# A change to a kernel

A Trainium2 kernel in raw Bass. Each change is traced through the code before it is run; then its result is given, and at the end why.

## The inputs

From the reference program:

~~~python
kernel_name = 'mk_cond_seq_d1_seqx_r4_557c2a'
_drawn_inputs = setup_inputs
def setup_inputs(seed: int=0):
    np.random.seed(seed)
    _w = jnp.asarray
    def _rec_inputs():
        import jax
        import jax.numpy as jnp
        _rk = jax.random.key(seed)
        x = -1.528e-05 + 0.9999 * jax.random.normal(jax.random.fold_in(_rk, 1), (64, 64, 512), jnp.float32)
        _lenS = 64 - jax.random.randint(jax.random.fold_in(_rk, 7), (64,), 0, max(1, 64 // 4) + 1, jnp.int32)
        _lenS2 = 64 - jax.random.randint(jax.random.fold_in(_rk, 8), (64,), 0, max(1, 64 // 4) + 1, jnp.int32)
        itok_B_1_2 = jax.random.randint(jax.random.fold_in(_rk, 11), (64,), 1, 3, jnp.int32)
        return (x, itok_B_1_2)
    x, itok_B_1_2 = _rec_inputs()
    def _L0_cond_setup():
        import jax, jax.numpy as jnp
        import numpy as np
        B, S, H = (8, 512, 512)
        BN = 256
        E = 3
        LN_EPS = 1e-05
        key = jax.random.key(seed)
        ks = jax.random.split(key, 8)
        stream = jax.random.randint(ks[0], (B,), 0, E, dtype=jnp.int32)
        hidden_states = jax.random.normal(ks[1], (B, S, H), dtype=jnp.float32)
        W_down = jax.random.normal(ks[2], (E, H, BN), dtype=jnp.float32) * 0.02
        b_down = jnp.zeros((E, BN), dtype=jnp.float32)
        W_up = jax.random.normal(ks[3], (E, BN, H), dtype=jnp.float32) * 0.02
        b_up = jnp.zeros((E, H), dtype=jnp.float32)
        ln_w = jnp.ones((E, H), dtype=jnp.float32)
        ln_b = jnp.zeros((E, H), dtype=jnp.float32)
        return {'stream': stream, 'hidden_states': hidden_states, 'W_down': W_down, 'b_down': b_down, 'W_up': W_up, 'b_up': b_up, 'ln_w': ln_w, 'ln_b': ln_b}
    _L0_cond_all = _L0_cond_setup()
    _L0_cond_in = {k: v for k, v in _L0_cond_all.items() if k in ('W_down', 'b_down', 'W_up', 'b_up', 'ln_w', 'ln_b')}
    del _L0_cond_all
    return {'x': x, 'itok_B_1_2': itok_B_1_2, 'L0_cond_W_down': _L0_cond_in['W_down'], 'L0_cond_b_down': _L0_cond_in['b_down'], 'L0_cond_W_up': _L0_cond_in['W_up'], 'L0_cond_b_up': _L0_cond_in['b_up'], 'L0_cond_ln_w': _L0_cond_in['ln_w'], 'L0_cond_ln_b': _L0_cond_in['ln_b']}
def setup_inputs(seed=0):
    import zlib
    import numpy as np
    out = dict(_drawn_inputs(seed))
    spreads = {'L0_cond_b_down': (0.0, 0.413),
     'L0_cond_b_up': (0.0, 0.1),
     'L0_cond_ln_w': (1.0, 0.2),
     'L0_cond_ln_b': (0.0, 0.1)}
    factors = {}
    for name, (base, spread) in spreads.items():
        noise = np.random.default_rng([zlib.crc32(name.encode()), seed]).standard_normal(out[name].shape)
        drawn = base * np.exp(spread * noise) if base else spread * noise
        out[name] = jnp.asarray(drawn.astype(out[name].dtype))
    for name, factor in factors.items():
        out[name] = (out[name] * factor).astype(out[name].dtype)
    return out
~~~

## The kernel

This version passes the check below. Parts that the changes do not touch are left out, as marked.

~~~python
from contextlib import ExitStack
import concourse.bass as bass
from concourse import mybir
F32 = mybir.dt.float32
F32R = mybir.dt.float32r
I32 = mybir.dt.int32
ALU = mybir.AluOpType
ACT = mybir.ActivationFunctionType
P = 128
LN_EPS = 1e-5
def adapter_program(nc, x, itok, w_down, b_down, w_up, b_up, ln_w, ln_b, out):
    B, S, H = x.shape
    E, _, BN = w_down.shape
    assert 2 * S == P and H % P == 0 and BN % P == 0 and B & (B - 1) == 0
    assert E == 3
    KH = H // P
    KB = BN // P
    B_ROWS = E + E * H // BN
    TILES = (B + E - 1) // 2
    SLOTS = 2 * TILES
    RANGE = 1 << (E * B - 1).bit_length()
    assert RANGE * SLOTS < 2 ** 24
    TO_EVEN = 1.5 * 2 ** 24
    LAST = TILES - 2
    FAR = 8
    DEEP = 4
    PAR = 2
    UNROLL = FAR
    STORE_A_LAG = FAR + 8
    STORE_B_LAG = 6
    YBANKS = 4
    EARLY = 3
    WARM_UPS = 8, 2, 2, 2
    with ExitStack() as ctx:
        def sb(name, shape, dt=F32):
            return ctx.enter_context(nc.sbuf_tensor(name, shape, dt))
        def ps(name, shape, dt=F32):
            return ctx.enter_context(nc.psum_tensor(name, shape, dt))
        def sem(name):
            return ctx.enter_context(nc.semaphore(name))
        ident = sb("ident", [P, P])
# ... lines 42 to 47 left out
        pick = sb("pick", [P, B_ROWS, P], F32R)
        gelu_junk = sb("gelu_junk", [P, 1])
        before = sb("before", [B, B])
        slot_row = sb("slot_row", [B, SLOTS])
        batch_col = sb("batch_col", [B, 1])
        wd = sb("wd", [P, E, KH, BN])
        wd_hi = sb("wd_hi", [P, E * KH * BN], F32R)
        wd_lo = sb("wd_lo", [P, E * KH * BN], F32R)
        wu = sb("wu", [P, E, KB, H])
        wu_hi = sb("wu_hi", [P, E * KB * H], F32R)
        wu_lo = sb("wu_lo", [P, E * KB * H], F32R)
        bd_rows = sb("bd_rows", [P, E * BN])
        bu_rows = sb("bu_rows", [P, E * H])
        lnw_rows = sb("lnw_rows", [P, E * H])
        lnb_rows = sb("lnb_rows", [P, E * H])
# ... lines 63 to 79 left out
        key_filled = sb("key_filled", [1, 1 + SLOTS], I32)
        key_f = sb("key_f", [1, 1 + SLOTS])
        slot_batch = sb("slot_batch", [1, SLOTS], I32)
        slot_batch_f = sb("slot_batch_f", [1, SLOTS])
        slot_same = sb("slot_same", [1, SLOTS])
        slot_store = sb("slot_store", [1, SLOTS], I32)
        io_table = sb("io_table", [1, 3 * (TILES + STORE_A_LAG)], I32)
        tile_expert = sb("tile_expert", [1, TILES], I32)
        up_down = sb("up_down", [1, 2 * TILES], I32)
        x_sb = sb("x_sb", [P, FAR, H])
# ... lines 90 to 104 left out
        hg_ps = [ps(f"hg_ps{i}", [P, 2 * BN]) for i in range(PAR)]
        h_ps = [hg[:, 0:BN] for hg in hg_ps]
        gT_ps = [hg[:, BN:2 * BN] for hg in hg_ps]
        y_ps = [ps(f"y_ps{i}", [P, H]) for i in range(YBANKS)]
        key_ps = hg_ps[1]
        bd_banks = [y_ps[E][:], hg_ps[0][:, 0:E * BN - H]]
        itok_in = sem("itok_in")
        wd_in = [sem(f"wd_in{e}") for e in range(E)]
# ... lines 113 to 115 left out
        lnb_in = sem("lnb_in")
        const_raw = sem("const_raw")
        const_ready = sem("const_ready")
        pick_ready = sem("pick_ready")
        ones_ready = sem("ones_ready")
        biases_clear = sem("biases_clear")
        biases_hi_ready = sem("biases_hi_ready")
        biases_lo_ready = sem("biases_lo_ready")
        sorting = sem("sorting")
        key_ready = sem("key_ready")
        slots_ready = sem("slots_ready")
        w_hi_ready = sem("w_hi_ready")
        wd_lo_ready = sem("wd_lo_ready")
        wu_lo_ready = sem("wu_lo_ready")
        x_in = [sem(f"x_in{i}") for i in range(FAR)]
        xT_ready = sem("xT_ready")
        xhi_ready = sem("xhi_ready")
        xlo_ready = sem("xlo_ready")
        h_ready = sem("h_ready")
        hb_ready = sem("hb_ready")
        g_ready = sem("g_ready")
        gT_ready = sem("gT_ready")
        ghi_ready = sem("ghi_ready")
        glo_ready = sem("glo_ready")
        y_ready = sem("y_ready")
        xb_ready = sem("xb_ready")
        spread = sem("spread")
        bd_ready = sem("bd_ready")
        bu_ready = sem("bu_ready")
        seeded = sem("seeded")
        stats_ready = sem("stats_ready")
        mv_ready = sem("mv_ready")
        var_ready = sem("var_ready")
# ... lines 149 to 153 left out
        stored = [sem(f"stored{i}") for i in range(FAR)]
        def ds(start, n):
            return bass.ds(start, n)
        def expert_of(eng, t):
            return nc.values_load(tile_expert[0:1, ds(t, 1)], engines=[eng.engine], min_val=0, max_val=E - 1,
                                  skip_runtime_bounds_check_because="the sort clamps the experts")
        def landed_count(t, c):
            return 32 * (t // FAR + 1) if isinstance(t, int) else t * (32 // FAR) + 32 - (32 // FAR) * (c % FAR)
        def tiles(eng, step, first, last):
            whole = (last + 1 - first) // UNROLL
            with eng.Fori(0, whole) as k:
                for c in range(UNROLL):
                    step(k * UNROLL + (first + c), (first + c) % UNROLL)
            for t in range(first + whole * UNROLL, last + 1):
                step(t, t % UNROLL)
        def from_tile(t, n):
            return not isinstance(t, int) or t >= n
        def exists(t):
            return not isinstance(t, int) or 0 <= t < TILES
        def rows_of(vector, rows):
            flat = vector if len(vector.shape) == 1 else vector.rearrange("e n -> (e n)")
            return flat.rearrange("(a n) -> a n", a=1).broadcast_to([rows, flat.shape[0]])
        def load_w_down(eng, e):
            eng.dma_start(wd[:, e, :, :], w_down[e].rearrange("(c p) n -> p c n", p=P)).then_inc(wd_in[e], 16)
        def load_w_up(eng, slot, e):
            eng.dma_start(wu[:, slot, :, :], w_up[ds(e, 1), :, :].rearrange("a (c p) n -> p (a c) n", p=P)).then_inc(
                wu_in[slot], 16)
        def w_down_low(eng, e):
            part = slice(e * KH * BN, (e + 1) * KH * BN)
            return eng.tensor_tensor(wd_lo[:, part], wd[:, e, :, :].rearrange("p c n -> p (c n)"),
                                     wd_hi[:, part].bitcast(F32), ALU.subtract)
        def w_up_low(eng, e):
            part = slice(e * KB * H, (e + 1) * KB * H)
            return eng.tensor_tensor(wu_lo[:, part], wu[:, e, :, :].rearrange("p c n -> p (c n)"),
                                     wu_hi[:, part].bitcast(F32), ALU.subtract)
        block = ctx.enter_context(nc.Block())
        @block.sync
        def _(sp):
            sp.wait_ge(biases_clear, 1)
            sp.wait_ge(itok_in, 16)
            sp.dma_start(biases[0:E, :], b_down).then_inc(biases_in, 16)
            sp.dma_start(biases[E:B_ROWS, :], b_up.rearrange("e (a n) -> (e a) n", n=BN)).then_inc(biases_in, 16)
            sp.wait_ge(slots_ready, 1)
            last_regs = [sp.alloc_register(f"last{i}") for i in range(2 * EARLY - 1)]
            io_regs = [sp.alloc_register(f"io{i}") for i in range(3)]
            def entries(t, first, n):
                sp.reg_load(io_regs[:n], io_table[0:1, ds(3 * t + first, n)])
                return [sp.snap(reg, min_val=0, max_val=B - 1) for reg in io_regs[:n]]
            def load(t, c, batches):
                if from_tile(t, FAR):
                    sp.wait_ge(xT_ready, t - FAR + 1)
                    sp.wait_ge(xb_ready, t - FAR + 1)
                for half in range(2):
                    batch = x[ds(batches[half], 1), :, :].rearrange("a s h -> (a s) h")
                    sp.dma_start(x_sb[half * S:(half + 1) * S, c % FAR, :], batch).then_inc(x_in[c % FAR], 16)
            def store(t, c, batch):
                if isinstance(t, int) and t >= LAST:
                    sp.wait_ge(last_ready, t - LAST + 1)
                else:
                    sp.wait_ge(res_ready, t + 1)
                sp.dma_start(out[ds(batch, 1), :, :].rearrange("a s h -> (a s) h"), res[0:S, c % FAR, :],
                             bounds_check="skip_entire_dma").then_inc(stored[c % FAR], 16)
            def entries_and_expert(t):
                sp.reg_load(io_regs, io_table[0:1, ds(3 * t, 3)])
                return ([sp.snap(reg, min_val=0, max_val=B - 1) for reg in io_regs[:2]],
                        sp.snap(io_regs[2], min_val=0, max_val=E - t))
            load(0, 0, entries(0, 0, 2))
            sp.wait_ge(slots_ready, 2)
            for t in range(1, E + 1):
                batches, e = entries_and_expert(t)
                load_w_up(sp, t - 1, e + (t - 1))
                load(t, t, batches)
            sp.dma_start(lnw_rows[:], rows_of(ln_w, P)).then_inc(lnw_in, 16)
            load(4, 4, entries(4, 0, 2))
            sp.dma_start(lnb_rows[:], rows_of(ln_b, P)).then_inc(lnb_in, 16)
            for t in range(5, STORE_A_LAG):
                load(t, t, entries(t, 0, 2))
            sp.wait_ge(slots_ready, 3)
            def body(t, c):
                batch_a, batch_b, out_a = entries(t, 0, 3)
                load(t, c, (batch_a, batch_b))
                store(t - STORE_A_LAG, c - STORE_A_LAG, out_a)
            tiles(sp, body, STORE_A_LAG, TILES - 1)
            sp.reg_load(last_regs, slot_store[0:1, SLOTS - 2 * EARLY:SLOTS - 1])
            for t in range(TILES - STORE_A_LAG, TILES - EARLY):
                store(t, t, *entries(t + STORE_A_LAG, 2, 1))
            for i in range(EARLY):
                t = TILES - EARLY + i
                store(t, t, sp.snap(last_regs[2 * i], min_val=0, max_val=B - 1))
            for i in range(FAR):
                sp.wait_ge(stored[i], 32 * len(range(i, TILES, FAR)))
        @block.gpsimd
        def _(pool):
            pool.memset(ident[:], 0.0).then_inc(const_raw, 1)
            pool.memset(before[:], 0.0).then_inc(const_raw, 1)
            pool.memset(half_neg[:], -0.5).then_inc(const_ready, 1)
            pool.iota(slot_row[:], pattern=[[1, SLOTS]], base=0, channel_multiplier=0,
                      allow_small_or_imprecise_dtypes=True).then_inc(const_ready, 1)
            pool.iota(batch_col[:], pattern=[[0, 1]], base=0, channel_multiplier=1,
                      allow_small_or_imprecise_dtypes=True).then_inc(const_ready, 1)
            pool.iota(top_row[:], pattern=[[-1, E]], base=E - 1, channel_multiplier=0).then_inc(const_ready, 1)
            pool.wait_ge(const_raw, 2)
            pool.affine_select(out=before[:], in_=before[:], compare_op=ALU.is_ge, fill=1.0, base=0,
                               pattern=[[1, B]], channel_multiplier=-1).then_inc(const_ready, 1)
            pool.affine_select(out=ident[:], in_=ident[:], compare_op=ALU.not_equal, fill=1.0, base=0,
                               pattern=[[-1, P]], channel_multiplier=1).then_inc(const_ready, 1)
            pool.wait_ge(slots_ready, 2)
            def add_bias(t, c):
                e = expert_of(pool, t)
                pool.wait_ge(x_in[c % FAR], landed_count(t, c))
                if from_tile(t, DEEP):
                    pool.wait_ge(seeded, t - DEEP + 1)
                pool.tensor_tensor(xb[:, c % DEEP, :], x_sb[:, c % FAR, :], bu_rows[:, ds(e * H, H)],
                                   ALU.add).then_inc(xb_ready, 1)
            def power(t, c):
                pool.wait_ge(var_ready, t + 1)
                pool.tensor_tensor(rstd[:, c % DEEP:c % DEEP + 1], var_eps[:, c % DEEP:c % DEEP + 1], half_neg[:],
                                   ALU.pow).then_inc(rstd_ready, 1)
            def shift(t, c):
                e = expert_of(pool, t)
                pool.wait_ge(normed_ready, t + 1)
                if from_tile(t, FAR):
                    pool.wait_ge(stored[c % FAR], landed_count(t - FAR, c))
                pool.tensor_tensor(res[:, c % FAR, :], normed[:, c % PAR, :], lnb_rows[:, ds(e * H, H)],
                                   ALU.add).then_inc(res_ready, 1)
            pool.wait_ge(bu_ready, E)
            for t in range(DEEP):
                add_bias(t, t)
            pool.wait_ge(lnb_in, 16)
            def body(t, c):
                if exists(t - 1):
                    shift(t - 1, c - 1)
                power(t, c)
                add_bias(t + DEEP, c + DEEP)
            for t in range(FAR + 1):
                body(t, t)
            tiles(pool, body, FAR + 1, TILES - 1 - DEEP)
            shift(LAST - 3, LAST - 3)
            power(LAST - 2, LAST - 2)
            power(LAST - 1, LAST - 1)
            shift(LAST - 2, LAST - 2)
            power(LAST, LAST)
            shift(LAST - 1, LAST - 1)
            power(LAST + 1, LAST + 1)
        @block.scalar
        def _(act):
# ... lines 300 to 304 left out
            def place(t):
                return nc.values_load(slot_store[0:1, ds(2 * t + 1, 1)], engines=[act.engine], min_val=0,
                                      max_val=B - 1,
                                      skip_runtime_bounds_check_because="the DMA skips what is beyond B - 1")
            def store(t, c, batch=None):
                if batch is None:
                    batch = place(t)
                if isinstance(t, int) and t >= LAST:
                    act.wait_ge(last_ready, t - LAST + 1)
                else:
                    act.wait_ge(res_ready, t + 1)
                act.dma_start(out[ds(batch, 1), :, :].rearrange("a s h -> (a s) h"), res[S:P, c % FAR, :],
                              bounds_check="skip_entire_dma").then_inc(stored[c % FAR], 16)
            def x_hi(t, c):
                act.wait_ge(xT_ready, t + 1)
                act.copy(xT_hi[:, c % PAR, :], xT_ps[c % PAR][:]).then_inc(xhi_ready, 1)
            def gelu(t, c):
                act.wait_ge(hb_ready, t + 1)
                act.activation(g[:, c % PAR, :], hb[:, c % PAR, :], ACT.Gelu).then_inc(g_ready, 1)
            def g_hi(t, c):
                act.wait_ge(gT_ready, t + 1)
                act.copy(gT_hi[:, c % PAR, :], gT_ps[c % PAR]).then_inc(ghi_ready, 1)
            def seed(t, c):
                act.wait_ge(xb_ready, t + 1)
                if from_tile(t, YBANKS):
                    act.wait_ge(scaled_ready, t - YBANKS + 1)
                act.copy(y_ps[c % YBANKS][:], xb[:, c % DEEP, :]).then_inc(seeded, 1)
            def rescale(t, c):
                act.wait_ge(scaled_ready, t + 1)
                act.wait_ge(rstd_ready, t + 1)
                if from_tile(t, PAR):
                    act.wait_ge(res_ready, t - PAR + 1)
                act.activation(normed[:, c % PAR, :], scaled[:, c % DEEP, :], ACT.Copy,
                               scale=rstd[:, c % DEEP:c % DEEP + 1]).then_inc(normed_ready, 1)
            def wd_high(e):
                act.wait_ge(wd_in[e], 16)
                act.copy(wd_hi[:, e * KH * BN:(e + 1) * KH * BN],
                         wd[:, e, :, :].rearrange("p c n -> p (c n)")).then_inc(w_hi_ready, 1)
            def wu_high(e):
                act.wait_ge(wu_in[e], 16)
                act.copy(wu_hi[:, e * KB * H:(e + 1) * KB * H],
                         wu[:, e, :, :].rearrange("p c n -> p (c n)")).then_inc(w_hi_ready, 1)
            def keep_down_bias(part):
                act.wait_ge(spread, part + 1)
                n = bd_banks[part].shape[1]
                act.copy(bd_rows[:, part * H:part * H + n], bd_banks[part]).then_inc(bd_ready, 1)
            def keep_up_bias(e):
                act.wait_ge(spread, len(bd_banks) + e + 1)
                act.copy(bu_rows[:, e * H:(e + 1) * H], y_ps[e][:]).then_inc(bu_ready, 1)
            act.wait_ge(const_ready, 6)
            act.copy(pick[:], ident[:, 0:B_ROWS].unsqueeze(2).broadcast_to([P, B_ROWS, P])).then_inc(pick_ready, 1)
            act.wait_ge(biases_in, 32)
            act.copy(biases_hi[:], biases[:]).then_inc(biases_hi_ready, 1)
            for e in range(E):
                wd_high(e)
            for part in range(len(bd_banks)):
                keep_down_bias(part)
            for e in range(E):
                keep_up_bias(e)
            x_hi(0, 0)
            wu_high(0)
            x_hi(1, 1)
            gelu(0, 0)
            wu_high(1)
            g_hi(0, 0)
            seed(0, 0)
            x_hi(2, 2)
            wu_high(2)
            def body(t, c):
                seed(t, c)
                if from_tile(t, 2):
                    g_hi(t - 1, c - 1)
                if from_tile(t, STORE_B_LAG):
                    store(t - STORE_B_LAG, c - STORE_B_LAG)
                gelu(t, c)
                x_hi(t + 2, c + 2)
                if from_tile(t, 3):
                    rescale(t - 3, c - 3)
            act.wait_ge(slots_ready, 3)
            for t in range(1, STORE_B_LAG + 2):
                body(t, t)
            tiles(act, body, STORE_B_LAG + 2, TILES - 3)
            last_places = [place(t) for t in range(TILES - EARLY, TILES)]
            last = TILES - 1
            g_hi(last - 2, last - 2)
            seed(last - 1, last - 1)
# ... lines 391 to 406 left out
        def _(dve):
            steps = [0]
            def link(ins):
                steps[0] += 1
                ins.then_inc(sorting, 1)
                dve.wait_ge(sorting, steps[0])
            dve.memset(ones[:], 1.0).then_inc(ones_ready, 1)
            dve.memset(biases[:], 0.0).then_inc(biases_clear, 1)
            dve.memset(key_filled[0:1, 0:1], -1)
            dve.memset(zero_row[:], 0.0)
            dve.wait_ge(const_ready, 6)
            dve.wait_ge(itok_in, 16)
            link(dve.tensor_scalar(itok_all[:], itok_all_i[:], 0.0, float(E - 1), ALU.max, ALU.min))
            dve.scalar_tensor_tensor(out=own_only[:], in0=itok_all[:], scalar=1.0, in1=ident[0:B, 0:B],
                                     op0=ALU.mult, op1=ALU.mult, accum_out=itok_own[:])
            for e in range(E - 1):
# ... lines 423 to 434 left out
            dve.tensor_scalar(key_col[:], pos[:], float(RANGE), code[:], ALU.mult, ALU.add)
            dve.tensor_scalar(onehot[:], slot_row[:], pos[:], None, ALU.is_equal).then_inc(key_ready, 1)
            dve.wait_ge(key_ready, 2)
            link(dve.tensor_tensor_scan(key_filled[:, 1:1 + SLOTS], key_ps[0:1, 0:SLOTS], zero_row[:], 0.0,
                                        ALU.max, ALU.max))
            io_view = io_table[:].rearrange("p (t n) -> p t n", n=3)
            dve.tensor_scalar(io_view[:, 0:TILES, 0:2], key_filled[:, 1:1 + SLOTS].rearrange("p (t n) -> p t n", n=2),
                              B - 1, None, ALU.bitwise_and).then_inc(slots_ready, 1)
            first_expert = tile_expert[:, 0:1].broadcast_to([1, E])
            link(dve.tensor_scalar(tile_expert[:], key_filled[:, 1:1 + SLOTS:2], B.bit_length() - 1, RANGE // B - 1,
# ... lines 445 to 447 left out
            dve.tensor_tensor(pair_view[:, :, 0], tile_expert[:], tile_expert[:, 0:1].broadcast_to([1, TILES]),
                              ALU.subtract)
            dve.tensor_copy(pair_view[:, 0:TILES - 1, 1], tile_expert[:, 1:TILES]).then_inc(slots_ready, 1)
            dve.wait_ge(biases_hi_ready, 1)
            dve.tensor_tensor(biases_lo[:], biases[:], biases_hi[:].bitcast(F32), ALU.subtract).then_inc(
                biases_lo_ready, 1)
            dve.tensor_copy(key_f[:], key_filled[:])
            link(dve.tensor_scalar(slot_batch[:], key_filled[:, 1:1 + SLOTS], B - 1, None, ALU.bitwise_and))
            link(dve.tensor_copy(slot_batch_f[:], slot_batch[:]))
            link(dve.tensor_tensor(slot_same[:], key_f[:, 1:1 + SLOTS], key_f[:, 0:SLOTS], ALU.is_equal))
            link(dve.scalar_tensor_tensor(out=slot_store[:], in0=slot_same[:], scalar=float(B), in1=slot_batch_f[:],
                                     op0=ALU.mult, op1=ALU.add))
            dve.tensor_copy(io_view[:, STORE_A_LAG:, 2], slot_store[:, 0:SLOTS:2]).then_inc(slots_ready, 1)
            near_regs = [dve.alloc_register(f"near{i}") for i in range(4)]
            def experts_near(t):
                dve.reg_load(near_regs, tile_expert[0:1, ds(t - 2, 4)])
                return [dve.snap(reg, min_val=0, max_val=E - 1) for reg in near_regs]
            for e in range(E):
                dve.wait_ge(w_hi_ready, e + 1)
                w_down_low(dve, e).then_inc(wd_lo_ready, 1)
            dve.wait_ge(slots_ready, 2)
            def x_lo(t, c):
                dve.wait_ge(xhi_ready, t + 1)
                dve.tensor_tensor(xT_lo[:, c % PAR, :], xT_ps[c % PAR][:], xT_hi[:, c % PAR, :].bitcast(F32),
                                  ALU.subtract).then_inc(xlo_ready, 1)
            def down_bias(t, c, e=None):
                if e is None:
                    e = expert_of(dve, t)
                dve.wait_ge(h_ready, t + 1)
                dve.tensor_tensor(hb[:, c % PAR, :], h_ps[c % PAR], bd_rows[:, ds(e * BN, BN)],
                                  ALU.add).then_inc(hb_ready, 1)
            def g_lo(t, c):
                dve.wait_ge(ghi_ready, t + 1)
                dve.tensor_tensor(gT_lo[:, c % PAR, :], gT_ps[c % PAR], gT_hi[:, c % PAR, :].bitcast(F32),
                                  ALU.subtract).then_inc(glo_ready, 1)
            def stats(t, c):
                dve.wait_ge(y_ready, t + 1)
                dve.bn_stats(r_stats[:, c % DEEP, :], y_ps[c % YBANKS][:]).then_inc(stats_ready, 1)
            def mean_var(t, c):
                dve.bn_aggr(r_mv[:, c % DEEP, :], r_stats[:, c % DEEP, :]).then_inc(mv_ready, 1)
            def variance(t, c):
                dve.wait_ge(mv_ready, t + 1)
                dve.tensor_scalar(var_eps[:, c % DEEP:c % DEEP + 1], r_mv[:, c % DEEP, 1:2], LN_EPS, None,
                                  ALU.add).then_inc(var_ready, 1)
            def scale(t, c, e=None):
                if e is None:
                    e = expert_of(dve, t)
                if isinstance(t, int) and t == 0:
                    dve.wait_ge(lnw_in, 16)
                dve.wait_ge(mv_ready, t + 1)
                if from_tile(t, DEEP):
                    dve.wait_ge(normed_ready, t - DEEP + 1)
                dve.scalar_tensor_tensor(out=scaled[:, c % DEEP, :], in0=y_ps[c % YBANKS][:],
                                         scalar=r_mv[:, c % DEEP, 0:1], in1=lnw_rows[:, ds(e * H, H)],
                                         op0=ALU.subtract, op1=ALU.mult).then_inc(scaled_ready, 1)
            def shift_last(t, e):
                dve.wait_ge(scaled_ready, t + 1)
                dve.wait_ge(rstd_ready, t + 1)
                dve.wait_ge(stored[t % FAR], landed_count(t - FAR, t))
                dve.scalar_tensor_tensor(out=res[:, t % FAR, :], in0=scaled[:, t % DEEP, :],
                                         scalar=rstd[:, t % DEEP:t % DEEP + 1], in1=lnb_rows[:, ds(e * H, H)],
                                         op0=ALU.mult, op1=ALU.add).then_inc(last_ready, 1)
            def wu_low(e):
                dve.wait_ge(w_hi_ready, E + e + 1)
                w_up_low(dve, e).then_inc(wu_lo_ready, 1)
            x_lo(0, 0)
            wu_low(0)
            dve.wait_ge(bd_ready, len(bd_banks))
            down_bias(0, 0)
            x_lo(1, 1)
            g_lo(0, 0)
            wu_low(1)
            down_bias(1, 1)
            x_lo(2, 2)
            wu_low(2)
            def body(t, c):
                near = experts_near(t) if from_tile(t, 2) else [None] * 4
                if exists(t - 1):
                    stats(t - 1, c - 1)
                if exists(t):
                    g_lo(t, c)
                if exists(t - 1):
                    dve.wait_ge(stats_ready, t)
                if exists(t + 1):
                    down_bias(t + 1, c + 1, near[3])
                if exists(t - 1):
                    mean_var(t - 1, c - 1)
                if exists(t - 1):
                    variance(t - 1, c - 1)
                if exists(t + 2):
                    x_lo(t + 2, c + 2)
                if exists(t - 1):
                    scale(t - 1, c - 1, near[1])
                return near[3], near[2]
            for t in range(1, 6):
                body(t, t % UNROLL)
            tiles(dve, body, 6, TILES - 3)
            e_last = body(TILES - 2, TILES - 2)
            last = TILES - 1
            stats(last - 1, last - 1)
            g_lo(last, last)
# ... lines 549 to 560 left out
        def _(pe):
            def warm_up(times, bank):
                for _ in range(times):
                    pe.matmul(bank[:, 0:P], ones[:], ones[:], start=True, stop=True)
            pe.wait_ge(ones_ready, 1)
            warm_up(WARM_UPS[0], xT_ps[1])
            pe.wait_ge(key_ready, 1)
            pe.matmul(key_ps[0:1, 0:SLOTS], key_col[:], onehot[:], start=True, stop=True).then_inc(key_ready, 1)
            def spread_row(bank, n, row):
                for part in (biases_hi, biases_lo):
                    mm = pe.matmul(bank[:, n * BN:(n + 1) * BN], pick[:, row, :], part[:],
                                   start=(n == 0 and part is biases_hi), stop=(part is biases_lo), skip_group_check=True)
                return mm
            warm_up(WARM_UPS[1], xT_ps[1])
            pe.wait_ge(pick_ready, 1)
            pe.wait_ge(biases_lo_ready, 1)
            spread_row(bd_banks[0], 0, 0)
            spread_row(bd_banks[0], 1, 1).then_inc(spread, 1)
            spread_row(bd_banks[1], 0, 2).then_inc(spread, 1)
            for e in range(E):
                spread_row(y_ps[e], 0, E + 2 * e)
                spread_row(y_ps[e], 1, E + 2 * e + 1).then_inc(spread, 1)
            warm_up(WARM_UPS[2], xT_ps[1])
            expert_regs = [pe.alloc_register(f"expert{i}") for i in range(2)]
            def experts_from(t):
                pe.reg_load(expert_regs, up_down[0:1, ds(2 * t, 2)])
                return [pe.snap(reg, min_val=0, max_val=E - 1) for reg in expert_regs]
            def up_slot(t):
                pe.reg_load(expert_regs[:1], up_down[0:1, ds(2 * t, 1)])
                return pe.snap(expert_regs[0], min_val=0, max_val=E - 1)
            def transpose_x(t, c):
                pe.wait_ge(x_in[c % FAR], landed_count(t, c))
                for k in range(KH):
                    mm = pe.transpose(xT_ps[c % PAR][:, k * P:(k + 1) * P], x_sb[:, c % FAR, k * P:(k + 1) * P], ident[:])
                mm.then_inc(xT_ready, 1)
            def down(t, c, e):
                w0 = e * (KH * BN)
                pe.wait_ge(xhi_ready, t + 1)
                h = h_ps[c % PAR]
                for x_half, w_half in ((xT_hi, wd_hi), (xT_hi, wd_lo), (xT_lo, wd_hi)):
                    if isinstance(t, int) and t == 0 and w_half is wd_lo:
                        pe.wait_ge(wd_lo_ready, E)
                    if x_half is xT_lo:
                        pe.wait_ge(xlo_ready, t + 1)
                    for k in range(KH):
                        mm = pe.matmul(h, x_half[:, c % PAR, k * P:(k + 1) * P], w_half[:, ds(w0 + k * BN, BN)],
                                       start=(w_half is wd_hi and x_half is xT_hi and k == 0),
                                       stop=(x_half is xT_lo and k == KH - 1))
                mm.then_inc(h_ready, 1)
            def transpose_g(t, c):
                pe.wait_ge(g_ready, t + 1)
                for k in range(KB):
                    mm = pe.transpose(gT_ps[c % PAR][:, k * P:(k + 1) * P], g[:, c % PAR, k * P:(k + 1) * P], ident[:])
                mm.then_inc(gT_ready, 1)
            def up(t, c, e):
                w0 = e * (KB * H)
                pe.wait_ge(ghi_ready, t + 1)
                if isinstance(t, int) and t == 0:
                    pe.wait_ge(w_hi_ready, E + 1)
                if isinstance(t, int) and t == 1:
                    pe.wait_ge(w_hi_ready, 2 * E)
                pe.wait_ge(seeded, t + 1)
                for n, (g_half, w_half) in enumerate(((gT_hi, wu_hi), (gT_hi, wu_lo), (gT_lo, wu_hi))):
                    if isinstance(t, int) and t == 0 and n == 1:
                        pe.wait_ge(wu_lo_ready, 1)
                    if isinstance(t, int) and t == 1 and n == 1:
                        pe.wait_ge(wu_lo_ready, E)
                    if g_half is gT_lo:
                        pe.wait_ge(glo_ready, t + 1)
                    for k in range(KB):
                        mm = pe.matmul(y_ps[c % YBANKS][:], g_half[:, c % PAR, k * P:(k + 1) * P],
                                       w_half[:, ds(w0 + k * H, H)], start=False,
                                       stop=(n == 2 and k == KB - 1), skip_group_check=True)
                mm.then_inc(y_ready, 1)
            pe.wait_ge(slots_ready, 2)
            transpose_x(0, 0)
            warm_up(WARM_UPS[3], hg_ps[1])
            pe.wait_ge(w_hi_ready, E)
            pe.wait_ge(bd_ready, len(bd_banks))
            down(0, 0, expert_of(pe, 0))
            transpose_x(1, 1)
            e0, e1 = experts_from(0)
            transpose_g(0, 0)
            down(1, 1, e1)
            transpose_x(2, 2)
            up(0, 0, e0)
            transpose_x(3, 3)
            def body(t, c):
                e_up, e_down = experts_from(t)
                transpose_g(t, c)
                down(t + 1, c + 1, e_down)
                if exists(t + 3):
                    transpose_x(t + 3, c + 3)
                up(t, c, e_up)
            body(1, 1)
            tiles(pe, body, 2, TILES - 4)
            body(TILES - 3, TILES - 3)
            body(TILES - 2, TILES - 2)
            e_up = up_slot(TILES - 1)
            transpose_g(TILES - 1, TILES - 1)
            up(TILES - 1, TILES - 1, e_up)
_INS = ['x', 'itok_B_1_2', 'L0_cond_W_down', 'L0_cond_b_down', 'L0_cond_W_up', 'L0_cond_b_up', 'L0_cond_ln_w',
        'L0_cond_ln_b']
def kernel(**inputs):
# ... lines 665 to 670 left out
    for name in _INS:
        a = _np.ascontiguousarray(inputs[name])
        arrays[f"in_{name}_dram"] = a
        args.append(nc.dram_tensor(f"in_{name}_dram", a.shape, _mybir.dt.from_np(a.dtype), kind="ExternalInput").ap())
    shape = inputs['x'].shape
    args.append(nc.dram_tensor("out_dram", shape, _mybir.dt.float32, kind="ExternalOutput").ap())
# ... lines 677 to 680 left out
~~~

## The check

Each version is built for the chip and then run in the instruction-level simulator with its race detector on. The run must end, and the outputs must be finite and agree with the reference within bounds. A version can fail by a data race, a semaphore race, a deadlock, NaN or inf, wrong values, a read of memory that it has not written, or a refusal by the build. The simulator fills memory that was never written with NaN and refuses most reads of bytes that still belong to an earlier tile.

## Change 1, to the kernel above

~~~diff
--- before.py
+++ after.py
@@ -30,7 +30,7 @@
     STORE_B_LAG = 6
     YBANKS = 4
     EARLY = 3
-    WARM_UPS = 8, 2, 2, 2
+    WARM_UPS = 9, 3, 2
     with ExitStack() as ctx:
         def sb(name, shape, dt=F32):
             return ctx.enter_context(nc.sbuf_tensor(name, shape, dt))
@@ -124,7 +124,9 @@
         sorting = sem("sorting")
         key_ready = sem("key_ready")
         slots_ready = sem("slots_ready")
-        w_hi_ready = sem("w_hi_ready")
+        wd_hi_ready = sem("wd_hi_ready")
+        wd_hi_last = sem("wd_hi_last")
+        wu_hi_ready = sem("wu_hi_ready")
         wd_lo_ready = sem("wd_lo_ready")
         wu_lo_ready = sem("wu_lo_ready")
         x_in = [sem(f"x_in{i}") for i in range(FAR)]
@@ -139,7 +141,8 @@
         glo_ready = sem("glo_ready")
         y_ready = sem("y_ready")
         xb_ready = sem("xb_ready")
-        spread = sem("spread")
+        up_spread = sem("up_spread")
+        down_spread = sem("down_spread")
         bd_ready = sem("bd_ready")
         bu_ready = sem("bu_ready")
         seeded = sem("seeded")
@@ -175,9 +178,16 @@
             return flat.rearrange("(a n) -> a n", a=1).broadcast_to([rows, flat.shape[0]])
         def load_w_down(eng, e):
             eng.dma_start(wd[:, e, :, :], w_down[e].rearrange("(c p) n -> p c n", p=P)).then_inc(wd_in[e], 16)
+        def load_half(eng, c, half, batch):
+            rows = x[ds(batch, 1), :, :].rearrange("a s h -> (a s) h")
+            eng.dma_start(x_sb[half * S:(half + 1) * S, c % FAR, :], rows).then_inc(x_in[c % FAR], 16)
         def load_w_up(eng, slot, e):
             eng.dma_start(wu[:, slot, :, :], w_up[ds(e, 1), :, :].rearrange("a (c p) n -> p (a c) n", p=P)).then_inc(
                 wu_in[slot], 16)
+        def w_down_high(eng, e):
+            copy = eng.copy if eng is nc.scalar else eng.tensor_copy
+            eng.wait_ge(wd_in[e], 16)
+            return copy(wd_hi[:, e * KH * BN:(e + 1) * KH * BN], wd[:, e, :, :].rearrange("p c n -> p (c n)"))
         def w_down_low(eng, e):
             part = slice(e * KH * BN, (e + 1) * KH * BN)
             return eng.tensor_tensor(wd_lo[:, part], wd[:, e, :, :].rearrange("p c n -> p (c n)"),
@@ -190,10 +200,8 @@
         @block.sync
         def _(sp):
             sp.wait_ge(biases_clear, 1)
-            sp.wait_ge(itok_in, 16)
             sp.dma_start(biases[0:E, :], b_down).then_inc(biases_in, 16)
             sp.dma_start(biases[E:B_ROWS, :], b_up.rearrange("e (a n) -> (e a) n", n=BN)).then_inc(biases_in, 16)
-            sp.wait_ge(slots_ready, 1)
             last_regs = [sp.alloc_register(f"last{i}") for i in range(2 * EARLY - 1)]
             io_regs = [sp.alloc_register(f"io{i}") for i in range(3)]
             def entries(t, first, n):
@@ -204,8 +212,7 @@
                     sp.wait_ge(xT_ready, t - FAR + 1)
                     sp.wait_ge(xb_ready, t - FAR + 1)
                 for half in range(2):
-                    batch = x[ds(batches[half], 1), :, :].rearrange("a s h -> (a s) h")
-                    sp.dma_start(x_sb[half * S:(half + 1) * S, c % FAR, :], batch).then_inc(x_in[c % FAR], 16)
+                    load_half(sp, c, half, batches[half])
             def store(t, c, batch):
                 if isinstance(t, int) and t >= LAST:
                     sp.wait_ge(last_ready, t - LAST + 1)
@@ -213,19 +220,22 @@
                     sp.wait_ge(res_ready, t + 1)
                 sp.dma_start(out[ds(batch, 1), :, :].rearrange("a s h -> (a s) h"), res[0:S, c % FAR, :],
                              bounds_check="skip_entire_dma").then_inc(stored[c % FAR], 16)
-            def entries_and_expert(t):
-                sp.reg_load(io_regs, io_table[0:1, ds(3 * t, 3)])
-                return ([sp.snap(reg, min_val=0, max_val=B - 1) for reg in io_regs[:2]],
-                        sp.snap(io_regs[2], min_val=0, max_val=E - t))
-            load(0, 0, entries(0, 0, 2))
+            head_regs = [sp.alloc_register(f"head{i}") for i in range(4)]
+            sp.wait_ge(slots_ready, 1)
+            sp.reg_load(head_regs, io_table[0:1, 0:4])
+            for t in range(2):
+                load_half(sp, t, 0, sp.snap(head_regs[3 * t], min_val=0, max_val=B - 1))
             sp.wait_ge(slots_ready, 2)
-            for t in range(1, E + 1):
-                batches, e = entries_and_expert(t)
-                load_w_up(sp, t - 1, e + (t - 1))
-                load(t, t, batches)
+            sp.reg_load(head_regs, io_table[0:1, 5:9])
+            load_w_up(sp, 0, sp.snap(head_regs[0], min_val=0, max_val=E - 1))
+            load(2, 2, [sp.snap(reg, min_val=0, max_val=B - 1) for reg in head_regs[1:3]])
+            load_w_up(sp, 1, sp.snap(head_regs[3], min_val=0, max_val=E - 2) + 1)
             sp.dma_start(lnw_rows[:], rows_of(ln_w, P)).then_inc(lnw_in, 16)
+            sp.reg_load(head_regs[:3], io_table[0:1, 9:12])
+            load(3, 3, [sp.snap(reg, min_val=0, max_val=B - 1) for reg in head_regs[:2]])
+            load_w_up(sp, 2, sp.snap(head_regs[2], min_val=0, max_val=E - 3) + 2)
+            sp.dma_start(lnb_rows[:], rows_of(ln_b, P)).then_inc(lnb_in, 16)
             load(4, 4, entries(4, 0, 2))
-            sp.dma_start(lnb_rows[:], rows_of(ln_b, P)).then_inc(lnb_in, 16)
             for t in range(5, STORE_A_LAG):
                 load(t, t, entries(t, 0, 2))
             sp.wait_ge(slots_ready, 3)
@@ -257,6 +267,10 @@
                                pattern=[[1, B]], channel_multiplier=-1).then_inc(const_ready, 1)
             pool.affine_select(out=ident[:], in_=ident[:], compare_op=ALU.not_equal, fill=1.0, base=0,
                                pattern=[[-1, P]], channel_multiplier=1).then_inc(const_ready, 1)
+            pool.wait_ge(const_ready, 6)
+            pool.tensor_copy(pick[:], ident[:, 0:B_ROWS].unsqueeze(2).broadcast_to([P, B_ROWS, P])).then_inc(
+                pick_ready, 1)
+            w_down_high(pool, E - 1).then_inc(wd_hi_last, 1)
             pool.wait_ge(slots_ready, 2)
             def add_bias(t, c):
                 e = expert_of(pool, t)
@@ -336,40 +350,32 @@
                     act.wait_ge(res_ready, t - PAR + 1)
                 act.activation(normed[:, c % PAR, :], scaled[:, c % DEEP, :], ACT.Copy,
                                scale=rstd[:, c % DEEP:c % DEEP + 1]).then_inc(normed_ready, 1)
-            def wd_high(e):
-                act.wait_ge(wd_in[e], 16)
-                act.copy(wd_hi[:, e * KH * BN:(e + 1) * KH * BN],
-                         wd[:, e, :, :].rearrange("p c n -> p (c n)")).then_inc(w_hi_ready, 1)
             def wu_high(e):
                 act.wait_ge(wu_in[e], 16)
                 act.copy(wu_hi[:, e * KB * H:(e + 1) * KB * H],
-                         wu[:, e, :, :].rearrange("p c n -> p (c n)")).then_inc(w_hi_ready, 1)
-            def keep_down_bias(part):
-                act.wait_ge(spread, part + 1)
-                n = bd_banks[part].shape[1]
-                act.copy(bd_rows[:, part * H:part * H + n], bd_banks[part]).then_inc(bd_ready, 1)
+                         wu[:, e, :, :].rearrange("p c n -> p (c n)")).then_inc(wu_hi_ready, 1)
             def keep_up_bias(e):
-                act.wait_ge(spread, len(bd_banks) + e + 1)
+                act.wait_ge(up_spread, e + 1)
                 act.copy(bu_rows[:, e * H:(e + 1) * H], y_ps[e][:]).then_inc(bu_ready, 1)
-            act.wait_ge(const_ready, 6)
-            act.copy(pick[:], ident[:, 0:B_ROWS].unsqueeze(2).broadcast_to([P, B_ROWS, P])).then_inc(pick_ready, 1)
+            head_regs = [act.alloc_register(f"act_head{i}") for i in range(4)]
+            w_down_high(act, 0).then_inc(wd_hi_ready, 1)
             act.wait_ge(biases_in, 32)
             act.copy(biases_hi[:], biases[:]).then_inc(biases_hi_ready, 1)
-            for e in range(E):
-                wd_high(e)
-            for part in range(len(bd_banks)):
-                keep_down_bias(part)
+            w_down_high(act, 1).then_inc(wd_hi_ready, 1)
+            act.wait_ge(slots_ready, 1)
+            act.reg_load(head_regs, io_table[0:1, 1:5])
+            for t in range(2):
+                load_half(act, t, 1, act.snap(head_regs[3 * t], min_val=0, max_val=B - 1))
             for e in range(E):
                 keep_up_bias(e)
             x_hi(0, 0)
+            x_hi(1, 1)
             wu_high(0)
-            x_hi(1, 1)
             gelu(0, 0)
-            wu_high(1)
             g_hi(0, 0)
             seed(0, 0)
             x_hi(2, 2)
-            wu_high(2)
+            wu_high(1)
             def body(t, c):
                 seed(t, c)
                 if from_tile(t, 2):
@@ -380,8 +386,12 @@
                 x_hi(t + 2, c + 2)
                 if from_tile(t, 3):
                     rescale(t - 3, c - 3)
+            body(1, 1)
+            wu_high(2)
+            for t in range(2, STORE_B_LAG):
+                body(t, t)
             act.wait_ge(slots_ready, 3)
-            for t in range(1, STORE_B_LAG + 2):
+            for t in range(STORE_B_LAG, STORE_B_LAG + 2):
                 body(t, t)
             tiles(act, body, STORE_B_LAG + 2, TILES - 3)
             last_places = [place(t) for t in range(TILES - EARLY, TILES)]
@@ -451,20 +461,21 @@
             dve.wait_ge(biases_hi_ready, 1)
             dve.tensor_tensor(biases_lo[:], biases[:], biases_hi[:].bitcast(F32), ALU.subtract).then_inc(
                 biases_lo_ready, 1)
-            dve.tensor_copy(key_f[:], key_filled[:])
-            link(dve.tensor_scalar(slot_batch[:], key_filled[:, 1:1 + SLOTS], B - 1, None, ALU.bitwise_and))
-            link(dve.tensor_copy(slot_batch_f[:], slot_batch[:]))
-            link(dve.tensor_tensor(slot_same[:], key_f[:, 1:1 + SLOTS], key_f[:, 0:SLOTS], ALU.is_equal))
-            link(dve.scalar_tensor_tensor(out=slot_store[:], in0=slot_same[:], scalar=float(B), in1=slot_batch_f[:],
-                                     op0=ALU.mult, op1=ALU.add))
-            dve.tensor_copy(io_view[:, STORE_A_LAG:, 2], slot_store[:, 0:SLOTS:2]).then_inc(slots_ready, 1)
             near_regs = [dve.alloc_register(f"near{i}") for i in range(4)]
             def experts_near(t):
                 dve.reg_load(near_regs, tile_expert[0:1, ds(t - 2, 4)])
                 return [dve.snap(reg, min_val=0, max_val=E - 1) for reg in near_regs]
-            for e in range(E):
-                dve.wait_ge(w_hi_ready, e + 1)
+            def keep_down_bias(part):
+                dve.wait_ge(down_spread, part + 1)
+                n = bd_banks[part].shape[1]
+                dve.tensor_copy(bd_rows[:, part * H:part * H + n], bd_banks[part]).then_inc(bd_ready, 1)
+            for e in range(E - 1):
+                dve.wait_ge(wd_hi_ready, e + 1)
                 w_down_low(dve, e).then_inc(wd_lo_ready, 1)
+            for part in range(len(bd_banks)):
+                keep_down_bias(part)
+            dve.wait_ge(wd_hi_last, 1)
+            w_down_low(dve, E - 1).then_inc(wd_lo_ready, 1)
             dve.wait_ge(slots_ready, 2)
             def x_lo(t, c):
                 dve.wait_ge(xhi_ready, t + 1)
@@ -508,18 +519,17 @@
                                          scalar=rstd[:, t % DEEP:t % DEEP + 1], in1=lnb_rows[:, ds(e * H, H)],
                                          op0=ALU.mult, op1=ALU.add).then_inc(last_ready, 1)
             def wu_low(e):
-                dve.wait_ge(w_hi_ready, E + e + 1)
+                dve.wait_ge(wu_hi_ready, e + 1)
                 w_up_low(dve, e).then_inc(wu_lo_ready, 1)
             x_lo(0, 0)
-            wu_low(0)
+            x_lo(1, 1)
             dve.wait_ge(bd_ready, len(bd_banks))
             down_bias(0, 0)
-            x_lo(1, 1)
+            wu_low(0)
             g_lo(0, 0)
-            wu_low(1)
             down_bias(1, 1)
             x_lo(2, 2)
-            wu_low(2)
+            wu_low(1)
             def body(t, c):
                 near = experts_near(t) if from_tile(t, 2) else [None] * 4
                 if exists(t - 1):
@@ -539,7 +549,17 @@
                 if exists(t - 1):
                     scale(t - 1, c - 1, near[1])
                 return near[3], near[2]
-            for t in range(1, 6):
+            body(1, 1)
+            wu_low(2)
+            body(2, 2)
+            dve.tensor_copy(key_f[:], key_filled[:])
+            link(dve.tensor_scalar(slot_batch[:], key_filled[:, 1:1 + SLOTS], B - 1, None, ALU.bitwise_and))
+            link(dve.tensor_copy(slot_batch_f[:], slot_batch[:]))
+            link(dve.tensor_tensor(slot_same[:], key_f[:, 1:1 + SLOTS], key_f[:, 0:SLOTS], ALU.is_equal))
+            link(dve.scalar_tensor_tensor(out=slot_store[:], in0=slot_same[:], scalar=float(B), in1=slot_batch_f[:],
+                                     op0=ALU.mult, op1=ALU.add))
+            dve.tensor_copy(io_view[:, STORE_A_LAG:, 2], slot_store[:, 0:SLOTS:2]).then_inc(slots_ready, 1)
+            for t in range(3, 6):
                 body(t, t % UNROLL)
             tiles(dve, body, 6, TILES - 3)
             e_last = body(TILES - 2, TILES - 2)
@@ -574,12 +594,12 @@
             warm_up(WARM_UPS[1], xT_ps[1])
             pe.wait_ge(pick_ready, 1)
             pe.wait_ge(biases_lo_ready, 1)
-            spread_row(bd_banks[0], 0, 0)
-            spread_row(bd_banks[0], 1, 1).then_inc(spread, 1)
-            spread_row(bd_banks[1], 0, 2).then_inc(spread, 1)
             for e in range(E):
                 spread_row(y_ps[e], 0, E + 2 * e)
-                spread_row(y_ps[e], 1, E + 2 * e + 1).then_inc(spread, 1)
+                spread_row(y_ps[e], 1, E + 2 * e + 1).then_inc(up_spread, 1)
+            spread_row(bd_banks[0], 0, 0)
+            spread_row(bd_banks[0], 1, 1).then_inc(down_spread, 1)
+            spread_row(bd_banks[1], 0, 2).then_inc(down_spread, 1)
             warm_up(WARM_UPS[2], xT_ps[1])
             expert_regs = [pe.alloc_register(f"expert{i}") for i in range(2)]
             def experts_from(t):
@@ -616,15 +636,19 @@
                 w0 = e * (KB * H)
                 pe.wait_ge(ghi_ready, t + 1)
                 if isinstance(t, int) and t == 0:
-                    pe.wait_ge(w_hi_ready, E + 1)
+                    pe.wait_ge(wu_hi_ready, 1)
                 if isinstance(t, int) and t == 1:
-                    pe.wait_ge(w_hi_ready, 2 * E)
+                    pe.wait_ge(wu_hi_ready, 2)
+                if isinstance(t, int) and t == 2:
+                    pe.wait_ge(wu_hi_ready, 3)
                 pe.wait_ge(seeded, t + 1)
                 for n, (g_half, w_half) in enumerate(((gT_hi, wu_hi), (gT_hi, wu_lo), (gT_lo, wu_hi))):
                     if isinstance(t, int) and t == 0 and n == 1:
                         pe.wait_ge(wu_lo_ready, 1)
                     if isinstance(t, int) and t == 1 and n == 1:
-                        pe.wait_ge(wu_lo_ready, E)
+                        pe.wait_ge(wu_lo_ready, 2)
+                    if isinstance(t, int) and t == 2 and n == 1:
+                        pe.wait_ge(wu_lo_ready, 3)
                     if g_half is gT_lo:
                         pe.wait_ge(glo_ready, t + 1)
                     for k in range(KB):
@@ -634,14 +658,14 @@
                 mm.then_inc(y_ready, 1)
             pe.wait_ge(slots_ready, 2)
             transpose_x(0, 0)
-            warm_up(WARM_UPS[3], hg_ps[1])
-            pe.wait_ge(w_hi_ready, E)
+            transpose_x(1, 1)
+            pe.wait_ge(wd_hi_ready, E - 1)
+            pe.wait_ge(wd_hi_last, 1)
             pe.wait_ge(bd_ready, len(bd_banks))
             down(0, 0, expert_of(pe, 0))
-            transpose_x(1, 1)
             e0, e1 = experts_from(0)
+            down(1, 1, e1)
             transpose_g(0, 0)
-            down(1, 1, e1)
             transpose_x(2, 2)
             up(0, 0, e0)
             transpose_x(3, 3)
@@ -653,7 +677,8 @@
                     transpose_x(t + 3, c + 3)
                 up(t, c, e_up)
             body(1, 1)
-            tiles(pe, body, 2, TILES - 4)
+            body(2, 2)
+            tiles(pe, body, 3, TILES - 4)
             body(TILES - 3, TILES - 3)
             body(TILES - 2, TILES - 2)
             e_up = up_slot(TILES - 1)
~~~

### Trace

1. Hunks in diff order.
 - `WARM_UPS` drops to three entries.
 - `w_hi_ready` splits into `wd_hi_ready`, `wd_hi_last`, `wu_hi_ready`; `spread` splits into `up_spread`, `down_spread`.
 - New helpers `load_half`, `w_down_high`.
 - SP: early `itok_in` wait removed, `slots_ready` wait moved; `head_regs` read `io_table` 0:4, 5:9, 9:12; half 0 of tiles 0 and 1 loaded here.
 - Pool: gains the `pick` copy and `wd_hi` part 2.
 - ACT: `wd_hi` parts 0 and 1, half 1 of tiles 0 and 1, reordered head, `slots_ready` 3 wait later.
 - DVE: takes `keep_down_bias`; store-table sort moved after `body(2, 2)`; `wu_low` reordered.
 - PE: spread order swapped, waits renamed, `transpose_x(1, 1)` and `down(1, 1, e1)` earlier, `body(2, 2)` peeled.

2. Are the head indices right? `io_table` holds tile t at 3t, 3t+1, 3t+2. SP's 0:4 gives regs 0 and 3: indices 0 and 3, the first batches of tiles 0 and 1. ACT's 1:5 gives indices 1 and 4, the second batches. SP's 5:9 gives tile 1's third entry, tile 2's batches (6, 7) and tile 2's third entry (8); 9:12 gives tile 3. The bounds E-1, E-2, E-3 with +0, +1, +2 match the old `E - t` and `e + (t - 1)`. The addresses are unchanged.

3. Who writes index 2, which both head loads touch? At `slots_ready` 1 only columns 0:2 are written. Column 2 is written for `STORE_A_LAG` onward and, in left-out lines, at least at 5, 8 and 11. The old tile 0 load took two entries and never touched index 2. The value loaded from it is never snapped on SP (`head_regs[2]`) or ACT (`head_regs[1]`) and reaches no address; SP's register is reloaded before it is snapped. NaN fill in an int32 word is just bits in an unused register. Neither load reaches index 5, the first expert word the old code consumed. Whether an unseen line writes index 2 after `slots_ready` 1 cannot be told; some risk remains here.

4. Semaphore `x_in[0]`: SP adds 16, ACT adds 16, and the waits ask for 32. Can a later DMA fill the count? `load(8)` waits `xT_ready` 1 and `xb_ready` 1, both after waits for 32. Only the two intended halves can meet it.

5. Pool work. `const_ready` receives exactly six increments (`half_neg`, `slot_row`, `batch_col`, `top_row`, `before`, `ident`), so the wait of 6 covers `ident` before `pick`. Both copies are SBUF to SBUF, which Pool may do; the Trainium skill bars only its PSUM access. `wd_hi` part 2 waits `wd_in[2]`; DVE's low part and PE wait `wd_hi_last`. The low part subtracts whatever Pool rounded, so values hold. ACT's branch rests on `eng is nc.scalar`, consistent with the block passing the engine object.

6. Bias banks. PE now writes `y_ps[0..2]`, then `y_ps[3]`, then `hg_ps[0]`. ACT reads `y_ps[e]` after `up_spread` e+1 while PE is on another bank. DVE reads `y_ps[3]` after `down_spread` 1 and `hg_ps[0]` after 2. The PSUM page of the Trainium skill makes access by two engines at once to the same bank and quadrant an error; here the banks differ. Does ACT's `seed(3, 3)` overtake DVE's read of `y_ps[3]`? `gelu(0, 0)` waits `hb_ready` 1, which DVE posts after waiting `bd_ready` 2. Closed. PE's `down(0, …)` also waits `bd_ready` 2 before `hg_ps[0]`. DVE's own read of `bd_rows` has that wait directly before it. Every column of `y_ps[0..3]` still gets a matmul write, so `start=False` still adds to the seed.

7. The PE head. `transpose_x(0)` and `(1)` fill two different banks. `down(0)` waits `xlo_ready` 1, `down(1)` waits 2, so `transpose_x(2)` overwrites bank 0 only after both readers, and `transpose_x(3)` likewise bank 1. `down(1)` writes `hg_ps[1]`, formerly `key_ps`; DVE's scan finished before `slots_ready` 1. The removed fourth warm-up wrote only that bank, and `WARM_UPS[3]` is gone. `down(2)` rewrites `hg_ps[0]` after `up(0)` waited `ghi_ready` 1 and `glo_ready` 1.

8. Is there a wait cycle in the head?
 - DVE: `x_lo` 0, 1, `down_bias(0)`, `wu_low(0)`, `g_lo(0)`, `down_bias(1)`, `x_lo(2)`, `wu_low(1)`. ACT: `x_hi` 0, 1, `wu_high(0)`, `gelu(0)`, `g_hi(0)`, `seed(0)`, `x_hi(2)`, `wu_high(1)`. `g_hi(0)` needs `transpose_g(0)`, after `down(1)`, which needs only `xlo_ready` 2, already posted.
 - `x_hi(3)` in ACT's `body(1, 1)` needs `transpose_x(3)` after `up(0)`, which has `wu_lo_ready` 1, `glo_ready` 1, `seeded` 1.
 - DVE `body(1, 1)` needs `g_hi(1)` in ACT's `body(2, 2)`, past `wu_high(2)`, which waits only a DMA. PE `up(1)` needs `wu_lo_ready` 2, posted earlier. `up(2)` needs 3, from `wu_low(2)` before DVE's `body(2, 2)`.
 - No cycle.

9. Can `up(1)` want slot 2 before it exists? Tokens are 1 or 2, so relative slots are 0 or 1; two waits suffice, and the third at t == 2 is static thanks to the peeled body. Dynamic tiles follow it in PE order.

10. Store table. `slots_ready` 3 now comes after DVE `body(2, 2)`, which needs `g_hi(2)` in ACT's `body(3)`. ACT waits for 3 only before body 6, the first with a store. SP reads third entries only after its wait; earlier loads stop at index 46, and the write begins at 50. The `link` chain keeps its order and count.

11. PE loop: 3 to 29 is 27 trips, three rounds of 8 (3..26), then 27..29 static, then bodies 30, 31. At t=3, `transpose_x(6)` uses slot 6; its dynamic count is 6·4+32−24 = 32. c agrees with t modulo 8 (`UNROLL` = `FAR` = 8), so no slot slips.

12. ACT's dropped `const_ready` wait guarded `ident` for `pick`, now Pool's; no later printed ACT instruction reads those constants. SP's dropped `itok_in` wait guarded no operand of the bias DMAs.

13. Forecast: the riskiest new access is DVE reading `y_ps[3]` and `hg_ps[0]`, closed by the `bd_ready` waits on PE and DVE. The residue is index 2 of `io_table`, loaded but unused. No certain fault was found; a pass is expected.

Verdict before the run: it passes the check (chance of passing: 83 in 100).

### Result

The version read memory that it had not written, or went out of bounds.

~~~text
RuntimeError: Attempt to read data for sbuf tensor io_table (id: 51) accessed memory that's partially uninitialized
~~~

## Trying a fix

Step 3 of the trace found this fault as its remaining risk. The partially uninitialized `io_table` access is index 2, covered by SP's `0:4` and ACT's `1:5`; an unused register still makes `reg_load` read the word. Separate one-word loads must replace both ranges.

~~~diff
--- before.py
+++ after.py
@@ -223,7 +223,6 @@
             head_regs = [sp.alloc_register(f"head{i}") for i in range(4)]
             sp.wait_ge(slots_ready, 1)
-            sp.reg_load(head_regs, io_table[0:1, 0:4])
             for t in range(2):
-                load_half(sp, t, 0, sp.snap(head_regs[3 * t], min_val=0, max_val=B - 1))
+                load_half(sp, t, 0, *entries(t, 0, 1))
             sp.wait_ge(slots_ready, 2)
             sp.reg_load(head_regs, io_table[0:1, 5:9])
@@ -358,5 +357,5 @@
                 act.wait_ge(up_spread, e + 1)
                 act.copy(bu_rows[:, e * H:(e + 1) * H], y_ps[e][:]).then_inc(bu_ready, 1)
-            head_regs = [act.alloc_register(f"act_head{i}") for i in range(4)]
+            head_regs = [act.alloc_register(f"act_head{i}") for i in range(2)]
             w_down_high(act, 0).then_inc(wd_hi_ready, 1)
             act.wait_ge(biases_in, 32)
@@ -364,7 +363,7 @@
             w_down_high(act, 1).then_inc(wd_hi_ready, 1)
             act.wait_ge(slots_ready, 1)
-            act.reg_load(head_regs, io_table[0:1, 1:5])
             for t in range(2):
-                load_half(act, t, 1, act.snap(head_regs[3 * t], min_val=0, max_val=B - 1))
+                act.reg_load(head_regs[t:t + 1], io_table[0:1, 3 * t + 1:3 * t + 2])
+                load_half(act, t, 1, act.snap(head_regs[t], min_val=0, max_val=B - 1))
             for e in range(E):
                 keep_up_bias(e)
~~~

SP now reads only indices 0 and 3, ACT only 1 and 4, all written before `slots_ready` reaches 1. The batches and DMA counts stay the same, and no new register is allocated. The one-word loads follow `entries` and `up_slot`. The stopped run may have hidden a later fault, chiefly in the reordered heads, but the printed waits there close, so a pass is likely. Chance of passing: 85 in 100.

The patched version passed the check.

The pass confirms that the two head loads were the fault, and the patch cures it: neither takes in the unwritten word any more. It was not run on a chip. "must replace both ranges" is too strong, since a value written there before `slots_ready` 1 would also serve. Given up is one load for two tiles on each engine; `5:9` and `9:12` need no mending.

## Why change 1 failed

The deciding rule comes from the stated check: a `reg_load` of unwritten bytes fails, whether or not the value is used. The old head stepped round the word: `entries(0, 0, 2)` took two words of tile 0, and `entries_and_expert(t)` took three only for tiles 1 to 3, after `slots_ready` 2.

By the code a chip would not be harmed: the stray word reached no address. A chip was not run.

The trace in hindsight. Step 3 reached the exact word, then set it aside with "NaN fill in an int32 word is just bits in an unused register". That assumed the check judges the use of a value, while the check lists the read itself as a failure.

The step also left open whether an unseen line writes the word. The printed code gave strong evidence against it: the old third-entry reads were for tiles 1 to 3 or came after `slots_ready` 3, and the late write `io_view[:, STORE_A_LAG:, 2]` starts at index 50. No printed line needed a value there.

Step 13 then ranked the word as a residue below the bias banks, and so forecast a pass. The recounted numbers hold: 27 trips in step 11, and 46 and 50 in step 10. But step 10's "SP reads third entries only after its wait" is true of the store entries alone: indices 2, 5, 8 and 11 are third entries too, and the changed head loads them before `slots_ready` 3.

To carry over. When a load is widened, as when separate small register loads are merged into one contiguous load of a table, check that every word in the range is written before the load, the unused ones included, because the simulator judges the read and not the use.
